# A change to a kernel

A Trainium2 kernel in raw Bass. Each change is traced through the code before it is run; then its result is given, and at the end why.

## The inputs

From the reference program:

~~~python
kernel_name = 'mk_hybrid_d2_jaxref_r8_0c78fb'
~~~

The reference program's inputs, by name, type and shape:

~~~text
L0_attn_a_x: float32 [4, 512, 128]
L0_attn_a_Wq: float32 [4, 128, 128]
L0_attn_a_Wk: float32 [4, 128, 128]
L0_attn_a_Wv: float32 [4, 128, 128]
L0_attn_a_Wo: float32 [4, 128, 128]
L0_attn_a_bo: float32 [4, 128]
L0_attn_a_ln1_g: float32 [4, 128]
L0_attn_a_ln1_b: float32 [4, 128]
L0_attn_a_W1: float32 [4, 128, 512]
L0_attn_a_b1: float32 [4, 512]
L0_attn_a_W2: float32 [4, 512, 128]
L0_attn_a_b2: float32 [4, 128]
L0_attn_a_ln2_g: float32 [4, 128]
L0_attn_a_ln2_b: float32 [4, 128]
L0_attn_b_w_attn: float32 [128, 384]
L0_attn_b_w_proj: float32 [128, 128]
L0_attn_b_embk: float32 [128, 8]
L0_attn_b_embv: float32 [128, 8]
L0_ffn_Wg: float32 [128, 8]
L0_ffn_bg: float32 [8]
L0_ffn_We: float32 [8, 128, 128]
L0_ffn_be: float32 [8, 128]
L1_attn_a_Wq: float32 [128, 128]
L1_attn_a_bq: float32 [128]
L1_attn_a_Wk: float32 [128, 128]
L1_attn_a_bk: float32 [128]
L1_attn_a_Wv: float32 [128, 128]
L1_attn_a_bv: float32 [128]
L1_attn_a_Wo: float32 [128, 128]
L1_attn_a_bo: float32 [128]
L1_attn_a_rel_k_emb: float32 [257, 8]
L1_attn_a_rel_v_emb: float32 [257, 8]
L1_attn_b_Wq: float32 [128, 128]
L1_attn_b_bq: float32 [128]
L1_attn_b_Wk: float32 [128, 128]
L1_attn_b_bk: float32 [128]
L1_attn_b_Wv: float32 [128, 128]
L1_attn_b_bv: float32 [128]
L1_attn_b_k_kernel: float32 [128, 256]
L1_attn_b_k_D: float32 [128]
L1_attn_b_ssm_kernel: float32 [128, 256]
L1_attn_b_D: float32 [128]
L1_attn_b_Wo: float32 [128, 128]
L1_attn_b_bo: float32 [128]
L1_ffn_wqkv: float32 [2, 128, 1536]
L1_ffn_q_scale: float32 [2, 64]
L1_ffn_k_scale: float32 [2, 64]
L1_ffn_wo: float32 [2, 512, 128]
L1_ffn_ln_g: float32 [2, 128]
L1_ffn_ln_b: float32 [2, 128]
L1_ffn_w1: float32 [2, 128, 682]
L1_ffn_b1: float32 [2, 682]
L1_ffn_w2: float32 [2, 341, 128]
L1_ffn_b2: float32 [2, 128]
~~~

## The kernel

This version passes the check below. Parts that the changes do not touch are left out, as marked.

~~~python
from contextlib import ExitStack
import concourse.bass as bass
from concourse import mybir
F32 = mybir.dt.float32
F32R = mybir.dt.float32r
ALU = mybir.AluOpType
ACT = mybir.ActivationFunctionType
AX = mybir.AxisListType
P = 128
C = 4
T = 512
NT = T // P
BANKS = 8
# ... lines 14 to 18 left out
HEADS_R, D_R, QG = 16, 8, 8
GROUPS = T // QG
TILES = C * GROUPS
CHUNKS = TILES // 4
# ... lines 23 to 29 stand in the diff
EV_LO, EV_W = 2 * P, 3 * P
SEG, NEAR_W = 3 * P + QG, 6 * P + QG
EXPERTS = 8
DEPTH_W, HEADS_W, D_W, WIN = 2, 8, 64, 64
# ... lines 34 to 37 left out
def columns(parts):
    at, out = 0, {}
    for name, width in parts:
        out[name] = (at, width)
        at += width
# ... lines 43 to 52 stand in the diff
WE, WE_W = columns([("experts", EXPERTS * P), ("gate", EXPERTS), ("be", P), ("bg", EXPERTS)])
WR, WR_W = columns([("q", 128), ("k", 128), ("v", 128), ("o", 128), ("bq", 1), ("bk", 1), ("bv", 1), ("bo", 1)])
WW, WW_W = columns([
# ... lines 56 to 63 left out
    def __init__(self, kind, n, k, load, stream, norm, updated, shift, affine, rotations, weighed, c=0, w=0, i=0, half=0, which=0, conv=0,
                 x="", pt=0, hp=0, src="", via="", dst="", gain=None, table=None, name="", u=0, tile=None):
# ... lines 66 to 68 left out
        self.affine, self.rotations, self.weighed = affine, rotations, weighed
        self.c, self.w, self.i = c, w, i
        self.half, self.which, self.conv = half, which, conv
        self.x, self.pt, self.hp = x, pt, hp
        self.src, self.via, self.dst = src, via, dst
# ... lines 74 to 115 left out
    banks, before, newest = [], [], [-1] * BANKS
    state = {"tile": 0, "stream": 0, "load": -1, "pool": range(BANKS)}
    lane_norm, lane_shift, lane_stream = [-1] * C, [-1] * C, [0] * C
    def add(kind, load=None, **more):
# ... lines 120 to 394 left out
        self.which, self.G, self.g = which, G, G % BATCH
        self.at = which * TILES + G
        self.batch = G // BATCH
# ... lines 398 to 405 left out
def hybrid_network(nc, ins, scratch, out):
    plan, released, bank_of, tile_before = make_plan()
    ctx = ExitStack()
    with ctx:
        def sb(name, shape, dtype=F32):
            return ctx.enter_context(nc.sbuf_tensor(name, shape, dtype))
        sems = {}
        def sem(name):
            if name not in sems:
                sems[name] = ctx.enter_context(nc.semaphore(name))
            return sems[name]
        bank = [ctx.enter_context(nc.psum_tensor(f"bank{b}", [P, T], F32)) for b in range(BANKS)]
# ... lines 418 to 423 left out
        shifted = sb("shifted", [P, C, T])
        const = sb("const", [P, CONST_W])
        slots = [sb(f"slot{s}", [P, SLOT]) for s in range(2)]
        with nc.sbuf_tensor("table", [P, 8192], F32) as table:
# ... lines 428 to 431 left out
        exact = sb("exact", [P, EXACT_W], F32R)
# ... lines 433 to 437 left out
        def carve(*shape):
            size = 1
            for s in shape:
                size *= s
            a = place[0][:, cursor[0]:cursor[0] + size]
            cursor[0] += size
            assert cursor[0] <= place[1], cursor[0]
            if len(shape) == 1:
                return a
            names = "abcde"[:len(shape)]
            return a.rearrange(f"p ({' '.join(names)}) -> p {' '.join(names)}",
                               **{n: s for n, s in zip(names[1:], shape[1:])})
# ... lines 450 to 453 left out
        PA = carve(3, LOC, 256)
        TA = carve(2, 2, T)
# ... lines 456 to 460 left out
        CN = carve(2, NB_A, LOC, 2, DH_A)
# ... lines 462 to 470 left out
        GL, GE, GG = carve(16, 8), carve(16, 8), carve(16, 8)
# ... lines 472 to 477 left out
        cursor[0] = 0
        place = [low, LOW]
# ... lines 480 to 486 stand in the diff
        cursor[0], place = 0, [halves, WORK_W - LOW]
        A4, AX4 = carve(2, 2, T), carve(2, 2, T)
        B4 = carve(2, T)
        EK_HI, EK_LO = carve(ET_W), carve(ET_W)
        place = [work, WORK_W]
        key_table = work[:, LOW + 2048:LOW + 2048 + ET_W]
# ... lines 493 to 497 left out
        at = WR_W + 2048 + T
# ... lines 499 to 501 left out
        PR = [PR3[:, 0], PR3[:, 1], PR3[:, 2], slots[1][:, WR_W + 2048:WR_W + 2048 + T]]
# ... lines 503 to 507 left out
        PW = carve(3, 4, 256)
# ... lines 509 to 515 left out
        rotary = table[:, 6144:8192].rearrange("p (a t) -> p a t", a=4)
# ... lines 517 to 524 left out
        inverse_dft = table[:, NT * 2 * DFT:NT * 2 * DFT + 2 * FT * T].rearrange("p (a t) -> p a t", a=2 * FT)
        token_io = squared[:, :, :].rearrange("p c (a f) -> p c a f", a=NT)
        token_out = centered[:, :, :].rearrange("p c (a f) -> p c a f", a=NT)
# ... lines 528 to 533 stand in the diff
            a, w = table_[name]
            s = slots[step.load % 2]
            return s[:, a + lo:a + lo + (w if width is None else width)]
# ... lines 537 to 544 stand in the diff
            return bank[bank_of[k]]
        block = ctx.enter_context(nc.Block())
        def source_ready(eng, s, c):
# ... lines 548 to 553 left out
        def reached(eng, name, count):
            if not isinstance(count, int) or count > 0:
                eng.wait_ge(sem(name), count)
        def score_columns(t):
            return t.nk * P if t.which or t.g < 4 else (t.nk - 1) * P + (t.g + 1) * QG
        def core_steps(which):
            for T_ in range(0, STEPS, 2):
                def st(work_, lag, T_=T_):
                    if 0 <= T_ - lag < TILES:
                        work_(Tile(which, T_ - lag))
                yield T_, st
        def batch_after(T_, lag):
            k, rest = divmod(T_ - lag, BATCH)
            return k if rest == 0 and 0 <= k < BATCHES else None
# ... lines 568 to 572 left out
        def _(sp):
# ... lines 574 to 577 left out
            def tables(s):
                if s.which < 2:
                    w = s.which
                    if w == 1:
                        sp.wait_ge(sem("r_head_copied"), BATCHES)
                        sp.wait_ge(sem("r_key_halves"), 2)
# ... lines 584 to 586 left out
                    if w == 0:
                        sp.dma_start(ET8[0:D_R, first:first + rows], embk).then_inc(sem("embk_loaded"), 16)
                    else:
                        for at in (P - 1, SEG + QG - 1):
                            sp.dma_start(ET8[0:D_R, at:at + rows], embk).then_inc(sem("embk_loaded"), 16)
                    sp.dma_start(padded[0:first, :], bc(embv[0:1, :], [first, D_R])).then_inc(sem("embv_padded"), 16)
                    sp.dma_start(padded[first:first + rows, :], embv).then_inc(sem("embv_padded"), 16)
# ... lines 594 to 597 left out
                    if w == 1:
                        sp.dma_start(VT, bass.AP(padded.tensor, EV_LO * D_R, [[4 * D_R, P], [D_R, 4], [1, D_R]])).then_inc(sem("embv_staged"), 16)
                        sp.dma_start(end_left, bass.AP(padded.tensor, 0, [[0, P], [1, D_R]])).then_inc(sem("embv_staged"), 16)
                        sp.dma_start(end_right, bass.AP(padded.tensor, (2 * T - 2) * D_R, [[0, P], [1, D_R]])).then_inc(sem("embv_staged"), 16)
                        relative = scratch[0]
                        sp.wait_ge(sem("embv_relative"), 2)
# ... lines 604 to 606 left out
                        sp.wait_ge(sem("embk_near"), 1)
                    else:
                        sp.wait_ge(sem("embk_widened"), 3)
                    wide = ET_W if w == 0 else NEAR_W
# ... lines 611 to 619 left out
                    else:
                        sp.wait_ge(sem("embv_relative_kept"), 32)
# ... lines 622 to 626 left out
                else:
                    sp.wait_ge(sem("r_head_copied"), 2 * BATCHES)
                    sp.dma_start(table[:, 6144:8192], ins["rotary"]).then_inc(sem("rotary_loaded"), 16)
                    sp.dma_start(table[:, 0:6144], ins["dft"]).then_inc(sem("dft_loaded"), 16)
            def weights(s):
                if s.load >= 2:
                    sp.wait_ge(sem("stream_done"), stage_ends[s.load - 2])
                src = ins["w" + s.name]
                sp.dma_start(slots[s.load % 2][:, 0:src.shape[1]], src).then_inc(sem(f"slot{s.load % 2}_loaded"), 16)
            def w_rotate(s):
                sp.wait_ge(sem("w_sin"), s.n + 1)
                step = D_W // 2
                for a in range(0, P, step):
                    to = a ^ step
                    sp.dma_start(R2[to:to + step, s.n % 3, :], RS[a:a + step, s.n % 3, :]).then_inc(sem(f"w_swapped{s.n % 3}"), 16)
            def enter(s):
                x = ins["x"][s.c].rearrange("(a p) f -> p a f", p=P)
                sp.dma_start(token_io[:, s.c], x).then_inc(sem(f"x_loaded{s.c}"), 16)
            def leave(s):
                sp.wait_ge(sem("token_out_done"), s.n + 1)
# ... lines 647 to 652 stand in the diff
                if s.kind == "w_rotate" and s.load + 1 in loads and loads[s.load + 1] not in order:
                    order.append(loads[s.load + 1])
                if s.kind in ("weights", "tables", "leave", "w_rotate") and s not in order:
# ... lines 656 to 658 left out
            sp.wait_ge(sem("out_written"), 16 * C)
        @block.tensor
        def _(pe):
# ... lines 662 to 666 left out
            def mm(o, l, r, start=True, stop=True):
                return pe.matmul(o, l, r, start=start, stop=stop)
# ... lines 669 to 680 left out
            def norm_mean(s):
                source_ready(pe, s, s.c)
                mm(take(s.k)[:, :], k_("mean"), streams[s.src][:, s.c, :]).then_inc(tile_full, 1)
            def norm_scale(s):
                pe.wait_ge(sem("norm_squared"), s.n + 1)
                mm(take(s.k)[:, :], k_("mean"), squared[:, s.c, :]).then_inc(tile_full, 1)
# ... lines 687 to 697 left out
            def a_context(s):
# ... lines 699 to 706 left out
                for u in range(1, NB_A):
                    dst = o[0:64, (u - 1) * 65:u * 65]
# ... lines 709 to 771 left out
            def gate(s):
                o = take(s.k)
                for c in range(C):
                    pe.wait_ge(sem("norm_done"), C * s.norm + c + 1)
                    for a in range(NT):
                        dst = o[:, (c * NT + a) * 8:(c * NT + a + 1) * 8]
# ... lines 778 to 808 left out
            def core(s):
# ... lines 810 to 813 left out
                pe.wait_ge(sem("r_constants"), 1)
# ... lines 815 to 821 left out
                def spread(t):
                    if t.g % 4 == 0:
# ... lines 824 to 828 left out
                        rows_ = A4 if s.which == 0 else AX4
                        for half in range(2):
                            to = QG * D_R * (1 - half)
# ... lines 832 to 843 left out
                def scores(t):
# ... lines 845 to 856 left out
                                  start=False, stop=(half == 1 and s.which == 1))
                    if s.which == 0:
                        last = mm(o[:, (t.nk - 1) * P:t.nk * P], exact_("causal_query"),
# ... lines 860 to 866 stand in the diff
                        last = pe.transpose(o[:, b * P:(b + 1) * P], PR[t.G % 4][:, b * P:(b + 1) * P], ident)
                    last.then_inc(sem("r_turned"), 1)
                def embedded(t):
                    pe.wait_ge(sem("r_turn_copied"), t.at + 1)
                    reached(pe, "r_chosen", t.at - 1)
                    o = bank[4 + t.G % 2]
# ... lines 873 to 876 left out
                    for j, b in enumerate(blocks):
                        apart, first = b - t.block + 1, (P - QG - QG * t.g) * D_R
                        if b < 0:
                            rows_ = k_("zeros")
                        elif s.which and t.block < 2:
                            rows_ = near_right[apart][:, first:first + QG * D_R]
                        else:
                            rows_ = value_table[:, P * D_R * apart + first:P * D_R * apart + first + QG * D_R]
                        for part in range(2):
                            to = 64 * (j % 2) + 32 * part
                            own = slice(QG // 2 * (1 - part), QG // 2 * (2 - part))
                            by_head = o[to:to + 32, 0:P].rearrange("p (h q) -> p h q", h=HEADS_R)
                            last = mm(by_head[:, :, own], rows_[:, 32 * part:32 * part + 32],
# ... lines 890 to 895 stand in the diff
                        return
                    lane, block = divmod(k, NT)
                    nk = NT if s.which else block + 1
                    two = sorted((2 * k % 3, (2 * k + 1) % 3))
                    moving = PT[:, two[0]:two[1] + 1:two[1] - two[0]]
# ... lines 901 to 907 stand in the diff
                                      start=((b, i) == steps[0]), stop=((b, i) == steps[-1]))
                        if (b, i) == steps[-1]:
                            last.then_inc(sem("r_values"), 1)
                def fold(T_):
                    for half, lag in enumerate(FOLDS[s.which]):
                        k = batch_after(T_, lag)
                        if k is None:
                            continue
                        pe.wait_ge(sem("r_chosen"), base + BATCH * k + QG * (half + 1))
# ... lines 917 to 923 left out
                        else:
                            pe.wait_ge(sem("r_diagonal"), min(CHUNKS * 2, CHUNKS + (T_ - 4) // 4 + 1))
                            reached(pe, "r_position_copied", 4 * folds_before(s.which, T_))
                            for i in range(4):
                                for to in range(C):
                                    last = mm(bank[6][32 * to:32 * to + 32, 0:64], k_("fold")[:, 32 * i:32 * i + 32],
                                              WB[:, half, C * i + to, :], start=(i == 0), stop=(i == 3))
                        last.then_inc(sem("r_folded"), 1)
                for T_, st in core_steps(s.which):
                    st(scores, SCORES)
                    st(scores, SCORES - 1)
# ... lines 935 to 940 stand in the diff
                    values(T_ + 1)
                    fold(T_)
                pe.wait_ge(sem("r_head_copied"), BATCHES * (s.which + 1))
                if s.which:
                    pe.wait_ge(sem("r_position_added"), 2 * BATCHES)
            def r_out(s):
                o = take(s.k)[:, :]
                mm(o, wt(s, WR, "o"), centered[:, s.c, :]).then_inc(tile_full, 1)
            def w_rotate(s):
                pe.wait_ge(sem("shift_done"), C * s.shift + s.c + 1)
                mm(take(s.k)[:, :], wt(s, WW, s.x, s.pt * P, P), shifted[:, s.c, :]).then_inc(tile_full, 1)
            def w_length(s):
                pe.wait_ge(sem("w_squared"), s.n + 1)
                mm(take(s.k)[:, :], k_("pair_ones"), SQW[:, s.which, :]).then_inc(tile_full, 1)
            def w_value(s):
                mm(take(s.k)[:, :], shifted[:, s.c, s.i * P:(s.i + 1) * P], wt(s, WW, "v")).then_inc(tile_full, 1)
            def w_scores(s):
                pe.wait_ge(sem("w_scaled"), 8 * (s.n // 8) + 2 * s.hp + 2)
                banks = [take(s.k + a) for a in range(2)]
                for u in range(2):
                    i = s.i + u
                    lo = 0 if i else WIN
                    for a in range(2):
                        rows_ = slice(D_W * a, D_W * a + D_W)
# ... lines 965 to 1071 left out
        def _(act):
# ... lines 1073 to 1075 left out
            def copy(dst, src):
                return act.activation(dst, src, ACT.Identity)
# ... lines 1078 to 1106 left out
            def a_turn(s):
                i = s.i % 2
                src, dst = full(s.k), TA[:, i, 0, :]
                if s.w:
                    copy(dst, src[:, :]).then_inc(sem("a_turned_act"), 1)
# ... lines 1112 to 1114 left out
            def a_heads(s):
                act.wait_ge(sem("a_valued"), (NT - 1) * (s.n + 1))
                copy(AT, tile_of(s.tile.k)[:, :]).then_inc(sem("a_heads"), 1)
# ... lines 1118 to 1126 left out
            def gate_turn(s):
                for c in range(C):
                    copy(GST[0:8, c * T:(c + 1) * T], full(s.k + c)[0:8, :]).then_inc(sem("gate_turned"), 1)
# ... lines 1130 to 1144 left out
            def core(s):
                def turned(t):
                    act.wait_ge(sem("r_turned"), t.at + 1)
                    m = t.G // QG
                    if t.G % QG == 0 and m >= 3:
                        act.wait_ge(sem("r_values"), BATCHES * s.which + (m - 3) // 2 + 1)
                    copy(PT[:, t.slot, 0:t.nk, :, t.cols].rearrange("p b h q -> p b q h"),
                         bank[2 + t.G % 2][:, 0:t.nk * P].rearrange("p (b q h) -> p b q h", b=t.nk, q=QG))\
                        .then_inc(sem("r_turn_copied"), 1)
                def exps(t):
# ... lines 1155 to 1166 stand in the diff
                full(s.k)
                act.activation(SQW[:, s.which, :], tile_of(s.k)[:, :], ACT.Square).then_inc(sem("w_squared"), 1)
            def w_length(s):
# ... lines 1170 to 1176 left out
            def w_value(s):
                copy(VW[:, s.c % 2, s.i, :], full(s.k)[:, :]).then_inc(sem("w_v_copied"), 1)
            def w_exps(s):
                small = small_w[:, s.n % 4]
                for u in range(2):
                    lo = 64 if s.i + u else P
                    for a in range(2):
                        row = PW[:, s.n % 3, 2 * u + a, lo:256]
                        one = 2 * u + a
                        act.wait_ge(sem("w_scored"), 4 * s.n + one + 1)
# ... lines 1187 to 1191 left out
            def w_turn(s):
                copy(*turned_columns(s, 0, full(s.k))).then_inc(sem("w_turned_act"), 1)
            def w_heads(s):
                act.wait_ge(sem("w_valued"), s.n + 1)
                copy(AW[:, s.hp, :], tile_of(s.tile.k)[:, :]).then_inc(sem("w_heads_copied"), 1)
# ... lines 1197 to 1201 left out
            def h_kernels(s):
                act.wait_ge(tile_full, s.k + 1)
                copy(KNT[:, :, 0:TAPS], tile_of(s.k)[:, :].rearrange("p (a t) -> p a t", a=2)).then_inc(sem("h_taps"), 1)
                for v in range(2):
                    for part in range(2):
                        copy(SPEC[:, v, part, :], full(s.k + 1 + 2 * v + part)[:, 0:DFT]).then_inc(sem("h_spectra"), 1)
            def h_project(s):
                act.activation(KH[:, s.c, :], full(s.k)[:, :], ACT.Identity, bias=wt(s, WH, "bk")).then_inc(sem("h_projected"), 1)
                act.activation(VH[:, s.c, :], full(s.k + 1)[:, :], ACT.Identity, bias=wt(s, WH, "bv")).then_inc(sem("h_projected"), 1)
                act.activation(QH[:, s.c, :], full(s.k + 2)[:, :], ACT.Identity, bias=wt(s, WH, "bq")).then_inc(sem("h_projected"), 1)
            def h_turn(s):
                copy(KTH[:, s.n % 2, :, :].rearrange("p a t -> p (a t)"), full(s.k)[:, :]).then_inc(sem("h_turned"), 1)
            def h_forward(s):
                for part in range(2):
                    copy(XH[:, s.n % 2, part, :], full(s.k + part)[:, 0:DFT]).then_inc(sem("h_transformed"), 1)
# ... lines 1217 to 1226 left out
        def _(dve):
            chain = [0]
            def link(instruction):
                chain[0] += 1
                instruction.then_inc(sem("vector_chain"), 1)
                dve.wait_ge(sem("vector_chain"), chain[0])
# ... lines 1233 to 1235 left out
            def tables(s):
                if s.which == 2:
                    return
                if s.which == 0:
                    lo, hi = T - P, T
                    dve.wait_ge(sem("embk_loaded"), 16)
                    dve.tensor_copy(ET8[:, 0:lo], bc(ET8[:, lo:lo + 1], [D_R, lo])).then_inc(sem("embk_widened"), 1)
# ... lines 1243 to 1245 left out
                    link(dve.tensor_tensor(ET8[:, lo:2 * T - 1], ET8[:, lo:2 * T - 1], bc(ET8[:, 0:1], [D_R, 2 * T - 1 - lo]), ALU.subtract))
                    dve.memset(ET8[:, 0:lo], 0.0).then_inc(sem("embk_widened"), 1)
                    return
                dve.wait_ge(sem("embv_staged"), 48)
                row = [P, 4, D_R]
# ... lines 1251 to 1257 stand in the diff
                right, left = P - 1, SEG + QG - 1
                fills = ((right + rows, SEG, right + rows - 1), (SEG, left, left), (0, right, left), (left + rows, NEAR_W + QG - 1, left + rows - 1))
                for lo, hi, one in fills:
                    link(dve.tensor_copy(ET8[:, lo:hi], bc(ET8[:, one:one + 1], [D_R, hi - lo])))
                for lo, hi, one in ((0, right + rows, right + rows), (left, NEAR_W + QG - 1, SEG)):
                    link(dve.tensor_tensor(ET8[:, lo:hi], ET8[:, lo:hi], bc(ET8[:, one:one + 1], [D_R, hi - lo]), ALU.subtract))
# ... lines 1264 to 1269 left out
            def add_residual(s, k, stream, bias=None):
                o = full(k)[:, :]
                if bias is None:
                    step = dve.tensor_tensor(stream[:, s.c, :], o, stream[:, s.c, :], ALU.add)
                else:
                    step = dve.scalar_tensor_tensor(out=stream[:, s.c, :], in0=o, scalar=bias, in1=stream[:, s.c, :],
# ... lines 1276 to 1285 left out
            def norm_scale(s):
                dst = streams[s.dst][:, s.c, :]
# ... lines 1288 to 1292 left out
                else:
                    dve.tensor_tensor(dst, centered[:, s.c, :], squared[:, s.c, :], ALU.mult).then_inc(sem("norm_done"), 1)
# ... lines 1295 to 1298 left out
            def a_project(s):
                b = s.c % 2
                dve.wait_ge(sem("a_rounded"), 2 * s.n + 1)
                dve.scalar_tensor_tensor(out=Q_BOTH[:, b, :], in0=whole_words(Q_HI[:, b, :]), scalar=k_("low_rows"),
                                         in1=full(s.k)[:, :], op0=ALU.mult, op1=ALU.add).then_inc(sem("a_q_split"), 1)
# ... lines 1304 to 1326 left out
            def a_context(s):
# ... lines 1328 to 1330 left out
                own = CN[0:64, s.c % 2, 1:8, :, 1, :]
# ... lines 1332 to 1353 left out
            def a_weigh(s):
                dve.wait_ge(sem("a_exp"), s.n + 1)
                dve.reciprocal(small_a[:, 8 + s.i % 4, 0:LOC], small_a[:, 4 + s.i % 4, 0:LOC]).then_inc(sem("a_inverted"), 1)
# ... lines 1357 to 1360 left out
            def gate(s):
                v = "p (t e) -> p t e"
                wide = [P, 16, EXPERTS]
# ... lines 1364 to 1367 left out
                dve.tensor_tensor(GL, GG, bc(gmax.unsqueeze(2), wide), ALU.subtract).then_inc(sem("gate_shifted"), 1)
# ... lines 1369 to 1373 left out
                other, own = bc(GG.unsqueeze(2), square), bc(GG.unsqueeze(3), square)
# ... lines 1375 to 1377 left out
                link(dve.tensor_tensor(CEQ, CEQ, bc(k_("lower").unsqueeze(1), [P, 16, 64]), ALU.mult))
# ... lines 1379 to 1383 left out
                dve.tensor_tensor(GS, GL, bc(gsum2.unsqueeze(2), wide), ALU.mult).then_inc(sem("gate_done"), 1)
            def expert(s):
                if s.half == 0 and s.c == 0:
                    dve.wait_ge(sem("gate_done"), s.n // (2 * C) + 1)
                for e in range(EXPERTS):
                    for a in range(2):
# ... lines 1390 to 1393 left out
                        if e == 0:
                            step = dve.tensor_scalar(acc, o, share, None, ALU.mult)
                        else:
                            dve.wait_ge(sem("expert_scaled"), 16 * s.n + 2 * (e - 1) + a + 1)
                            step = dve.scalar_tensor_tensor(out=acc, in0=o, scalar=share, in1=acc, op0=ALU.mult, op1=ALU.add)
                        step.then_inc(sem("expert_scaled"), 1)
            def expert_out(s):
# ... lines 1401 to 1408 stand in the diff
                dve.tensor_tensor(EK_LO, key_table, whole_words(EK_HI), ALU.subtract).then_inc(sem("r_key_halves"), 1)
            def r_project(s):
                if s.which == 0:
# ... lines 1412 to 1417 stand in the diff
                link(dve.tensor_copy(QR_HI[:, s.c, :].bitcast(F32R), whole))
                dve.tensor_tensor(QR_LO[:, s.c, :], whole, QR_HI[:, s.c, :], ALU.subtract).then_inc(sem("r_q_copied"), 1)
                dve.wait_ge(sem("r_keys_copied"), C * s.which + s.c + 1)
                scalar, op = (float(D_R) ** -0.5, ALU.mult) if s.which == 0 else (wt(s, WR, "bk"), ALU.add)
# ... lines 1422 to 1433 stand in the diff
                    if t.G % QG == 0:
                        reached(dve, "r_folded", 2 * BATCHES * s.which + 2 * (t.batch - 1) + half + 1 if t.batch else 0)
                    dve.tensor_tensor(WB[:, half, :, t.cols], bank[4 + t.G % 2][:, 0:P].rearrange("p (h q) -> p h q", h=HEADS_R),
                                      k_("own_query").rearrange("p (h q) -> p h q", h=HEADS_R), ALU.mult)\
                        .then_inc(sem("r_chosen"), 1)
# ... lines 1439 to 1450 left out
                def position_copy(T_):
                    for half, lag in enumerate(FOLDS[s.which]):
                        k = batch_after(T_, lag + 2)
                        if s.which == 0 or k is None:
                            continue
                        dve.wait_ge(sem("r_folded"), 2 * BATCHES + folds_before(s.which, T_))
                        if k == 0 and half == 0:
                            dve.wait_ge(sem("r_heads_cleared"), 1)
# ... lines 1459 to 1467 stand in the diff
                        dve.scalar_tensor_tensor(out=heads, in0=PH[rows_, :, :], scalar=EVC[rows_, side:side + 1], in1=heads,
                                                 op0=ALU.add, op1=ALU.add).then_inc(sem("r_position_added"), 1)
                        dve.wait_ge(sem("r_position_added"), folds_before(1, T_))
                def head_copy(T_):
                    k = batch_after(T_, VALUES + QG)
# ... lines 1473 to 1499 stand in the diff
                t = 0 if s.x == "q" else 2
                if s.n == 0:
                    dve.wait_ge(sem("rotary_loaded"), 16)
                reached(dve, "w_scaled", s.n - 2)
                dve.wait_ge(sem("w_squared"), s.n + 1)
                dve.scalar_tensor_tensor(out=R1[:, s.n % 3, :], in0=full(s.k)[:, :], scalar=wt(s, WW, s.x + "s"),
                                         in1=rotary[:, t, :], op0=ALU.mult, op1=ALU.mult).then_inc(sem("w_cos"), 1)
                dve.scalar_tensor_tensor(out=RS[:, s.n % 3, :], in0=full(s.k)[:, :], scalar=wt(s, WW, s.x + "s"),
                                         in1=rotary[:, t + 1, :], op0=ALU.mult, op1=ALU.mult).then_inc(sem("w_sin"), 1)
            def w_scale(s):
                dve.wait_ge(sem("w_added"), s.n + 1)
                dve.wait_ge(sem("w_inverse"), s.n + 1)
                dve.scalar_tensor_tensor(out=(QW if s.x == "q" else KW)[:, s.pt, :], in0=RNW[:, s.which, :], scalar=1e12,
                                         in1=R1[:, s.n % 3, :], op0=ALU.min, op1=ALU.mult).then_inc(sem("w_scaled"), 1)
            def w_scores(s):
                small = small_w[:, s.n % 4]
                banks = [full(s.k + a) for a in range(2)]
                for u in range(2):
                    lo = 64 if s.i + u else P
                    for a in range(2):
                        one = 2 * u + a
# ... lines 1521 to 1527 left out
            def w_weigh(s):
                dve.wait_ge(sem("w_exp"), s.n + 1)
                dve.reciprocal(small_w[:, s.n % 4, 8:12], small_w[:, s.n % 4, 4:8]).then_inc(sem("w_inverted"), 1)
            def w_out(s):
                add_residual(s, s.k, inner)
            def w_mlp(s):
                for j in range(HT_W):
                    o = full(s.k + 2 * j + 1)[:, :]
                    dve.wait_ge(sem("w_gelu"), HT_W * s.n + j + 1)
                    dve.scalar_tensor_tensor(out=HW[:, s.n % 2, j, :], in0=o, scalar=wt(s, WW, "b1a", j, 1),
                                             in1=GW[:, s.n % 2, j, :], op0=ALU.add, op1=ALU.mult).then_inc(sem("w_gated"), 1)
# ... lines 1539 to 1567 left out
        def _(pool):
# ... lines 1569 to 1594 left out
            def gate(s):
                if s.n == 0:
                    pool.wait_ge(sem("value_table"), 32)
                    rows_ = value_table.rearrange("p (x d) -> p x d", d=D_R)
                    pool.tensor_tensor(rows_, rows_, bc(far_before[:, 0:D_R].unsqueeze(1), [P, EV_W, D_R]), ALU.subtract)\
                        .then_inc(sem("value_table_relative"), 1)
            def core(s):
# ... lines 1602 to 1604 left out
                def spread(t):
# ... lines 1606 to 1617 left out
                    elif s.which:
# ... lines 1619 to 1622 left out
                        wide = [P, 4 * QG, C, HEADS_R // C]
# ... lines 1624 to 1626 left out
                def lane_values(T_):
# ... lines 1628 to 1633 left out
                    if lane:
                        pool.wait_ge(sem("r_values"), BATCHES * s.which + NT * lane)
                    for i in range(4):
                        dst = VS[:, :, :, i, D_R * i:D_R * i + D_R].rearrange("p b s d -> p (b s) d")
# ... lines 1638 to 1640 left out
                        else:
                            step = pool.tensor_tensor(dst, src, bc(far_before[:, 0:D_R].unsqueeze(1), [P, 4 * NT, D_R]), ALU.add)
# ... lines 1643 to 1649 left out
            def a_weigh(s):
                lo = 0 if s.w else P
                pool.wait_ge(sem("a_inverted"), s.n + 1)
                row = PA[:, s.i % 3, :, lo:256]
                pool.tensor_tensor(row, row, bc(small_a[:, 8 + s.i % 4, 0:LOC].unsqueeze(2), [P, LOC, 256 - lo]), ALU.mult)\
                    .then_inc(sem("a_weighed"), 1)
            def w_weigh(s):
                pool.wait_ge(sem("w_inverted"), s.n + 1)
                row = PW[:, s.n % 3, :, 64:256]
                pool.tensor_tensor(row, row, bc(small_w[:, s.n % 4, 8:12].unsqueeze(2), [P, 4, 192]), ALU.mult).then_inc(sem("w_weighed"), 1)
# ... lines 1660 to 1670 left out
            for s in plan:
                if s.kind in parts:
                    parts[s.kind](s)
# ... lines 1674 to 1687 stand in the diff
    put("spread_mask", p[:, None] // D_R == np.arange(HEADS_R)[None, :])
    x = np.arange(192)[None, :]
    put("repeat", (p[:, None] % D_R == x % D_R) & (x // 64 == 1))
    put("diag_query", p[:, None] % 64 // D_R == p[None, :] // HEADS_R)
    put("causal_query", p[:, None] == p[None, :] // HEADS_R)
    x = np.arange(2 * P - QG)[None, :]
# ... lines 1694 to 1713 left out
    rotary = np.stack([cos * scale, sin * scale, cos / scale, sin / scale], 1).reshape(P, 4 * T).astype(np.float32)
    theta = np.pi * (np.arange(DFT) + 0.5) / DFT
    turn = np.arange(T)[:, None] * theta[None, :]
    forward = np.concatenate([np.cos(turn), -np.sin(turn)], 1).reshape(NT, P, 2 * DFT).transpose(1, 0, 2)
# ... lines 1718 to 1724 stand in the diff
    def pack(name, names, width, parts):
        a = np.zeros((P, width), np.float32)
        for key, value in parts.items():
            at, w = names[key]
            value = value.reshape(value.shape[0], -1)
# ... lines 1730 to 1794 left out
~~~

## The check

Each version is built for the chip and then run in the instruction-level simulator with its race detector on. The run must end, and the outputs must be finite and agree with the reference within bounds. A version can fail by a data race, a semaphore race, a deadlock, NaN or inf, wrong values, a read of memory that it has not written, or a refusal by the build. The simulator fills memory that was never written with NaN and refuses most reads of bytes that still belong to an earlier tile.

## Change 1, to the kernel above

~~~diff
--- before.py
+++ after.py
@@ -23,7 +23,7 @@
 BATCH = 16
 BATCHES = TILES // BATCH
 SCORES, TURN, EMBED, CHOSEN = 6, 8, 10, 12
-FOLDS, VALUES = ((24, 26), (18, 26)), 24
+FOLDS, VALUES, INVERSE = ((24, 26), (24, 26)), 24, 22
 STEPS = TILES + BATCH + 2
 assert STEPS % 2 == 0
 ET_W = 2 * T - QG
@@ -43,10 +43,10 @@
     return out, at
 CONST, CONST_W = columns([
     ("ident", 128), ("mean", 128), ("ones", 128), ("pair_ones", 128), ("own_query", 128), ("fold", 128),
-    ("zeros", 64), ("spread_mask", 16), ("repeat", 192), ("causal_query", 128), ("causal_rows", 248), ("diag_query", 128), ("local_mask", 256),
-    ("low_rows", 1), ("swap_mask", 64), ("window_mask", 192), ("linear_mask", 64), ("lower", 64), ("eps", 4)])
-EXACT_W = sum(CONST[name][1] for name in ("repeat", "causal_query", "causal_rows"))
-WORK_W, LOW = 23328, 16168
+    ("zeros", 64), ("spread_mask", 16), ("diag_query", 128), ("local_mask", 256),
+    ("head_rows", 128), ("swapped_rows", 128), ("row_query", 8), ("low_rows", 1), ("swap_mask", 64), ("window_mask", 192), ("linear_mask", 64), ("lower", 64), ("eps", 4)])
+EXACT, EXACT_W = columns([("repeat", 192), ("causal_query", 128), ("causal_rows", 248)])
+WORK_W, LOW = 23776, 16616
 WA, WA_W = columns([
     ("q_loc", 128), ("k_loc", 128), ("qkv", 256), ("o", 128), ("w1", HID_A), ("w2", HID_A),
     ("bo", 1), ("g1", 1), ("b1n", 1), ("b1", 4), ("b2", 1), ("g2", 1), ("b2n", 1)])
@@ -480,7 +480,8 @@
         QR_HI, QR_LO = squared, inner
         VR = normed[:, :, :].rearrange("p c (a f) -> p c a f", a=NT)
         PR3 = carve(3, T)
-        NBR, RSR, RIR = carve(4), carve(8), carve(8)
+        NBR, RSR, RIR = carve(4), carve(2, BATCH), carve(BATCH)
+        SPREAD_INVERSE, INVERSE_SUMS = carve(P), carve(2, P)
         VS = carve(NT, 4, 4, 32)
         PT = carve(3, NT, HEADS_R, QG * QG)
         PH, EVC = carve(C, 64), carve(3)
@@ -528,6 +529,7 @@
         def k_(name):
             a, w = CONST[name]
             return const[:, a:a + w]
+        exact_staged = shifted[:, :, :].rearrange("p c t -> p (c t)")[:, 0:EXACT_W]
         ident = k_("ident")
         eps_col = k_("eps")
         def wt(step, table_, name, lo=0, width=None):
@@ -537,8 +539,8 @@
         def bc(ap, shape):
             return ap.broadcast_to(shape)
         def exact_(name):
-            a, w = CONST[name]
-            return exact[:, a - CONST["repeat"][0]:a - CONST["repeat"][0] + w]
+            a, w = EXACT[name]
+            return exact[:, a:a + w]
         def whole_words(ap):
             return ap.bitcast(F32)
         def tile_of(k):
@@ -647,6 +649,7 @@
                 sp.dma_start(out[s.c].rearrange("(a p) f -> p a f", p=P), token_out[:, s.c])\
                     .then_inc(sem("out_written"), 16)
             sp.dma_start(const[:, :], ins["const"]).then_inc(sem("const_loaded"), 16)
+            sp.dma_start(exact_staged, ins["exact"]).then_inc(sem("exact_loaded"), 16)
             order = [s for s in plan if s.kind == "enter"] + [s for s in plan if s.kind == "weights"][:2]
             loads = {s.load: s for s in plan if s.kind == "weights"}
             for s in plan:
@@ -860,7 +863,7 @@
                                   exact_("causal_rows")[:, P - QG - QG * t.g:2 * P - QG - QG * t.g], start=False)
                     last.then_inc(sem("r_scores"), 1)
                 def turn(t):
-                    pe.wait_ge(sem("r_normal"), t.at + 1)
+                    pe.wait_ge(sem("r_exp"), t.at + 1)
                     reached(pe, "r_turn_copied", t.at - 1)
                     o = bank[2 + t.G % 2]
                     for b in range(t.nk):
@@ -890,6 +893,16 @@
                                       PT[:, t.slot, max(b, 0), :, t.cols][:, :, own],
                                       start=(j < 2), stop=(j + 2 >= len(blocks)))
                     last.then_inc(sem("r_embedded"), 1)
+                def inverse(T_):
+                    k = batch_after(T_, INVERSE)
+                    if k is None:
+                        return
+                    pe.wait_ge(sem("r_inverse_spread"), BATCHES * s.which + k + 1)
+                    reached(pe, "r_head_copied", BATCHES * s.which + k)
+                    last = mm(bank[7][:, P:2 * P], k_("head_rows"), SPREAD_INVERSE)
+                    if s.which:
+                        last = mm(bank[7][:, 2 * P:3 * P], k_("swapped_rows"), SPREAD_INVERSE)
+                    last.then_inc(sem("r_inverse"), 1)
                 def values(T_):
                     k, part = divmod(T_ - VALUES, BATCH)
                     if not (0 <= k < BATCHES and part < QG):
@@ -901,7 +914,7 @@
                     steps = [(b, i) for b in range(nk) for i in range(4)]
                     if part == 0:
                         pe.wait_ge(sem("r_values_spread"), 4 * (C * s.which + lane) + 4)
-                        reached(pe, "r_head_copied", BATCHES * s.which + k)
+                        pe.wait_ge(sem("r_inverse_copied"), BATCHES * s.which + k + 1)
                     for b, i in steps[-(-part * len(steps) // QG):-(-(part + 1) * len(steps) // QG)]:
                         for strip in range(4):
                             last = mm(bank[7][32 * strip:32 * strip + 32, 0:P], VS[:, b, strip, i, :], moving[:, :, b, 4 * strip + i, :],
@@ -935,6 +948,7 @@
                     st(spread, SCORES - 2)
                     st(turn, TURN)
                     st(turn, TURN - 1)
+                    inverse(T_)
                     st(embedded, EMBED)
                     st(embedded, EMBED - 1)
                     values(T_)
@@ -1155,12 +1169,21 @@
                     act.wait_ge(sem("r_max"), t.at + 1)
                     n = score_columns(t)
                     act.activation(PR[t.G % 4][:, 0:n], bank[t.G % 2][:, 0:n], ACT.Exp, bias=NBR[:, t.G % 4:t.G % 4 + 1],
-                                   accum_out=RSR[:, t.G % 8:t.G % 8 + 1]).then_inc(sem("r_exp"), 1)
+                                   accum_out=RSR[:, t.batch % 2, t.g:t.g + 1]).then_inc(sem("r_exp"), 1)
+                def inverse(T_):
+                    k = batch_after(T_, INVERSE)
+                    if k is None:
+                        return
+                    act.wait_ge(sem("r_inverse"), BATCHES * s.which + k + 1)
+                    reached(act, "r_head_copied", BATCHES * s.which + k)
+                    copy(INVERSE_SUMS[:, 0:1 + s.which, :], bank[7][:, P:(2 + s.which) * P].rearrange("p (a t) -> p a t", a=1 + s.which))\
+                        .then_inc(sem("r_inverse_copied"), 1)
                 for T_, st in core_steps(s.which):
                     st(exps, SCORES)
                     st(exps, SCORES - 1)
                     st(turned, TURN)
                     st(turned, TURN - 1)
+                    inverse(T_)
             def w_rotate(s):
                 if s.c == 0 and s.pt == 0 and s.x == "q":
                     act.wait_ge(sem("norm_done"), C * (s.norm + 1))
@@ -1251,7 +1274,7 @@
                 dve.tensor_tensor(VT_LEFT, VT, bc(end_left.unsqueeze(1), row), ALU.subtract).then_inc(sem("embv_relative"), 1)
                 dve.tensor_tensor(VT_RIGHT, VT, bc(end_right.unsqueeze(1), row), ALU.subtract).then_inc(sem("embv_relative"), 1)
                 for a, end in enumerate((end_left, end_right)):
-                    link(dve.tensor_tensor(PH[:, 0, 0:D_R], end, k_("repeat")[:, 64:64 + D_R], ALU.mult))
+                    link(dve.tensor_tensor(PH[:, 0, 0:D_R], end, whole_words(exact_("repeat"))[:, 64:64 + D_R], ALU.mult))
                     link(dve.tensor_reduce(out=EVC[:, a:a + 1], in_=PH[:, 0, 0:D_R], axis=AX.X, op=ALU.add))
                 dve.wait_ge(sem("embk_loaded"), 48)
                 rows = 2 * P + 1
@@ -1401,8 +1424,8 @@
                 add_residual(s, s.k, outer)
             def r_tables(s):
                 if s.which == 0:
-                    a = CONST["repeat"][0]
-                    dve.tensor_copy(exact[:, :], const[:, a:a + EXACT_W]).then_inc(sem("r_constants"), 1)
+                    dve.wait_ge(sem("exact_loaded"), 16)
+                    dve.tensor_copy(exact[:, :], exact_staged).then_inc(sem("r_constants"), 1)
                 dve.wait_ge(sem("key_table"), 16 * 2 * QG * (s.which + 1))
                 dve.tensor_copy(EK_HI, key_table).then_inc(sem("r_key_halves"), 1)
                 dve.wait_ge(sem("r_key_halves"), 2 * s.which + 1)
@@ -1412,6 +1435,7 @@
                     whole = full(s.k)[:, :]
                 else:
                     if s.c == 0:
+                        link(dve.tensor_tensor(EVC[:, 0:2], EVC[:, 0:2], bc(wt(s, WR, "bv"), [P, 2]), ALU.add))
                         dve.tensor_scalar(EVC[:, 2:3], wt(s, WR, "bq"), float(D_R) ** -0.5, None, ALU.mult).then_inc(sem("r_bias_scaled"), 1)
                     dve.wait_ge(sem("r_q_whole"), s.c + 1)
                     whole = centered[:, s.c, :]
@@ -1422,12 +1446,16 @@
                 dve.scalar_tensor_tensor(out=KR_LO[:, s.c, :], in0=tile_of(s.k + 1)[:, :], scalar=scalar,
                                          in1=whole_words(KR_HI[:, s.c, :]), op0=op, op1=ALU.subtract).then_inc(sem("r_keys_split"), 1)
             def core(s):
-                def normal(t):
-                    inverse = RIR[:, t.G % 8:t.G % 8 + 1]
-                    row = PR[t.G % 4][:, 0:score_columns(t)]
-                    dve.wait_ge(sem("r_exp"), t.at + 1)
-                    link(dve.reciprocal(inverse, RSR[:, t.G % 8:t.G % 8 + 1]))
-                    dve.tensor_scalar(row, row, inverse, None, ALU.mult).then_inc(sem("r_normal"), 1)
+                def inverse(T_):
+                    k = batch_after(T_, INVERSE)
+                    if k is None:
+                        return
+                    dve.wait_ge(sem("r_exp"), s.which * TILES + BATCH * (k + 1))
+                    reached(dve, "r_inverse", BATCHES * s.which + k)
+                    link(dve.reciprocal(RIR, RSR[:, k % 2, :]))
+                    wide = [P, BATCH, QG]
+                    dve.tensor_tensor(SPREAD_INVERSE.rearrange("p (t q) -> p t q", q=QG), bc(RIR.unsqueeze(2), wide),
+                                      bc(k_("row_query").unsqueeze(1), wide), ALU.mult).then_inc(sem("r_inverse_spread"), 1)
                 def chosen(t):
                     half = t.G // QG % 2
                     dve.wait_ge(sem("r_embedded"), t.at + 1)
@@ -1459,9 +1487,12 @@
                         lane, block = divmod(k, NT)
                         to = block * P + 64 * half
                         rows_ = slice(32 * lane, 32 * lane + 32)
+                        dve.wait_ge(sem("r_inverse_copied"), BATCHES + k + 1)
+                        dve.wait_ge(sem("r_head_copied"), BATCHES + sum(VALUES + QG + BATCH * one < T_ for one in range(BATCHES)))
                         for one in range(C):
-                            copied = dve.tensor_copy(PH[rows_, one, :], bank[6][32 * one:32 * one + 32, 0:64])
-                            copied.then_inc(sem("r_position_copied"), 1)
+                            own = slice(32 * one, 32 * one + 32)
+                            dve.tensor_tensor(PH[rows_, one, :], bank[6][own, 0:64], INVERSE_SUMS[own, 1, 64 * half:64 * half + 64], ALU.mult)\
+                                .then_inc(sem("r_position_copied"), 1)
                         dve.wait_ge(sem("r_position_copied"), 4 * folds_before(1, T_))
                         side = 0 if block >= 2 else 1
                         heads = centered[rows_, :, to:to + 64]
@@ -1473,27 +1504,30 @@
                     if k is None:
                         return
                     dve.wait_ge(sem("r_values"), BATCHES * s.which + k + 1)
+                    dve.wait_ge(sem("r_inverse_copied"), BATCHES * s.which + k + 1)
                     if s.which == 0:
                         dve.wait_ge(sem("r_folded"), 2 * k + 2)
                     lane, block = divmod(k, NT)
                     places = [(0, 0, P)] if halves_of(k)[0] == 0 else [(0, 64, 64), (64, 0, 64)]
                     for to, src, n in places:
                         dst, o = centered[:, lane, block * P + to:block * P + to + n], bank[7][:, src:src + n]
+                        weigh = INVERSE_SUMS[:, 0, to:to + n]
                         if s.which == 0:
-                            last = dve.tensor_copy(dst, o)
+                            last = dve.tensor_tensor(dst, o, weigh, ALU.mult)
                         else:
-                            last = dve.scalar_tensor_tensor(out=dst, in0=o, scalar=wt(s, WR, "bv"), in1=dst, op0=ALU.add, op1=ALU.add)
+                            weighed = PH.rearrange("p a q -> p (a q)")[:, to:to + n]
+                            link(dve.tensor_tensor(weighed, o, weigh, ALU.mult))
+                            last = dve.tensor_tensor(dst, dst, weighed, ALU.add)
                     last.then_inc(sem("r_head_copied"), 1)
                 for T_, st in core_steps(s.which):
                     st(chosen, CHOSEN)
                     st(chosen, CHOSEN - 1)
                     position_copy(T_)
                     head_copy(T_)
+                    inverse(T_)
                     st(maxima, SCORES)
                     st(maxima, SCORES - 1)
-                    st(normal, SCORES)
                     st(diagonal, SCORES - 2)
-                    st(normal, SCORES - 1)
             def r_out(s):
                 add_residual(s, s.k, outer, wt(s, WR, "bo") if s.which else None)
             def w_rotate(s):
@@ -1674,14 +1708,18 @@
 def shape_constants():
     import numpy as np
     p = np.arange(P)
-    const = np.zeros((P, CONST_W), np.float32)
+    const, exact = np.zeros((P, CONST_W), np.float32), np.zeros((P, EXACT_W), np.float32)
     def put(name, a):
-        at, w = CONST[name]
-        const[:a.shape[0], at:at + w] = a
+        whole, (at, w) = (const, CONST[name]) if name in CONST else (exact, EXACT[name])
+        whole[:a.shape[0], at:at + w] = a
     put("ident", np.eye(P))
     put("mean", np.full((P, P), 1.0 / P))
     put("ones", np.ones((P, P)))
     put("pair_ones", p[:, None] // D_W == p[None, :] // D_W)
+    row = p[:, None] % HEADS_R
+    put("head_rows", row == p[None, :] // D_R)
+    put("swapped_rows", row == C * (p[None, :] % 32 // D_R) + p[None, :] // 32)
+    put("row_query", p[:, None] // HEADS_R == np.arange(QG)[None, :])
     put("low_rows", np.where(p[:, None] % 32 < DH_A, 0.0, -1.0))
     put("own_query", QG - 1 - p[:, None] % 64 // D_R == p[None, :] % QG)
     put("fold", (p[None, :] // 32 == p[None, :] % 32 // D_R) & (p[:, None] % D_R == p[None, :] % D_R))
@@ -1718,7 +1756,7 @@
     inverse = np.concatenate([np.cos(turn).T, -np.sin(turn).T], 0) / DFT
     inverse = inverse.reshape(2 * FT, P, T).transpose(1, 0, 2)
     dft = np.concatenate([forward.reshape(P, -1), inverse.reshape(P, -1)], 1).astype(np.float32)
-    return {"const": const, "rotary": rotary, "dft": dft}
+    return {"const": const, "exact": exact, "rotary": rotary, "dft": dft}
 def lay_out(inputs):
     import numpy as np
     arrays = {}
~~~

### Trace

1. The hunks in order.
- Constants: `FOLDS[1]` goes from (18, 26) to (24, 26); `INVERSE` = 22.
- `CONST` loses `repeat`, `causal_query`, `causal_rows` to a new `EXACT` table and gains `head_rows`, `swapped_rows`, `row_query`. `WORK_W` and `LOW` grow by 448.
- Carving: `RSR` becomes (2, 16), `RIR` 16; new `SPREAD_INVERSE` (128) and `INVERSE_SUMS` (2, 128).
- `exact_staged` is a view of the first 568 columns of `shifted`; `exact_` indexes `EXACT`.
- SP: a DMA of `ins["exact"]` into `exact_staged` at the start, semaphore `exact_loaded`.
- PE: `turn` waits on `r_exp`; new `inverse` writes `bank[7][:, 128:256]` and `[:, 256:384]`; `values` waits on `r_inverse_copied`.
- ACT: `exps` accumulates into `RSR[:, batch % 2, g]`; new `inverse` copies bank 7 to `INVERSE_SUMS`.
- DVE: `tables` reads `repeat` from `exact`; `r_tables` copies `exact_staged` to `exact`; `r_project` adds `bv` to `EVC[:, 0:2]`; `normal` is replaced by `inverse`; `position_copy` and `head_copy` multiply by `INVERSE_SUMS`.
- Host: new constants and the `exact` array.

2. Space. The carve grows by (32 − 8) + (16 − 8) + 128 + 256 = 416 words, inside the 448 added to `LOW`. `CONST` loses 568 columns and gains 264, so it shrinks by 304. The net growth is 144 words, 576 bytes a partition. `exact` keeps 192 + 128 + 248 = 568 words. The total cannot be formed from the printed lines.

3. Do the staged constants survive until they are read? The write is `sp.dma_start(exact_staged, ins["exact"])`, issued directly after the `const` load, ahead of every plan step. The only read is `dve.tensor_copy(exact[:, :], exact_staged)` in `r_tables` with `which == 0`. The staged bytes are `shifted[:, 0, 0:512]` and `shifted[:, 1, 0:56]`, the working buffer of lanes 0 and 1.

4. Where does `r_tables` stand in the plan? The plan lines are left out. The printed code does place it after earlier stages. `key_table` is `work[:, LOW + 2048:...]`, and `work` is carved again from `cursor[0] = 0` for the r stage, over the area of `PA`, `TA`, `CN` and `GL`. `r_tables` waits for `key_table`, which is loaded behind the SP `tables` step. Pool's `gate` at `s.n == 0` waits for `value_table`, so the first `tables` lies before the first gate. The DVE handlers stand in the order `a_*`, `gate`, `expert`, `r_tables`. The a stage likely runs before the copy.

5. Is `shifted` written in those stages? The plan keeps `lane_shift` and a `shift` field on every step, and `shift_done` is counted as `C * s.shift + s.c + 1`, which implies several shift rounds. The printed reads of `shifted` by that name are in `w_rotate` and `w_value`. The writer of `shifted` is left out. If a shift round precedes `r_tables`, two things follow. The only wait on `exact_loaded` is in `r_tables`, so that first engine write to `shifted[:, 0]` has no wait on the DMA's own semaphore before it. The Trainium skill, DMA: Bandwidth & Descriptors, states that only the full completion semaphore says the data landed, that completion is not FIFO per issuing engine, and that a later k = 1 DMA's semaphore says nothing about an earlier k = 16 DMA's other 15 engines. The copy would also pick up activations in place of constants. If no shift round precedes it, the DMA is ordered before later writes through `exact_loaded`, `r_constants` and the r stage. The printed lines leave this open.

6. The moved read in DVE `tables`. It is reached only for `which == 1`, after `embv_staged`. SP's side of it waits `r_head_copied >= BATCHES`, which follows core 0, whose PE side waited `r_constants`. `exact` is written before this read.

7. Bank 7, batch k, base B = 16·which. PE `inverse` runs at T_ = 22 + 16k, after `r_head_copied >= B + k`, which DVE raises at T_ = 32 + 16(k − 1) = 16 + 16k. ACT copies after `r_inverse`. PE `values` part 0 at 24 + 16k waits `r_inverse_copied >= B + k + 1`, so the ACT read has finished. `values` ends at part 7, T_ + 1 = 31 + 16k; `head_copy` reads at 32 + 16k after `r_values`. Each access is chained to the previous one. The `start=True` of `inverse` clears the bank's bits between accumulation groups only. For k = 15, `inverse` is at 262, `head_copy` at 272, and STEPS = 256 + 18 = 274 includes 272.

8. Deadlock. DVE `inverse` at 22 + 16k waits `r_exp >= 16(k + 1)`, tile 16k + 15. That tile's `exps` and `maxima` run at T_ = 16k + 20 through `SCORES - 1`, earlier in both queues. PE `inverse` needs only DVE work up to the same T_; DVE's `chosen` at T_ needs `embedded` of tiles T_ − 12 and T_ − 11, which PE issued at T_ − 2. ACT's `inverse` follows `turned`, fed by PE's `turn` before PE's `inverse`. No cycle forms.

9. `PR` without `normal`. `exps(t)` writes `PR[G % 4]`, last read by `turn(t − 4)`. At one T_, ACT runs exps of T_ − 6 and T_ − 5; one step earlier it ran `turned` of T_ − 10 and T_ − 9, which waited `r_turned`. Those are the tiles four back, so the overwrite is ordered.

10. `RSR` and `RIR`. `RSR[:, k % 2]` is rewritten by tile 16(k + 2) at T_ = 16k + 38. ACT has passed its `inverse` of batch k, which waited `r_inverse`, behind `r_inverse_spread`, behind the reciprocal. `RIR` and `SPREAD_INVERSE` are rewritten after `r_inverse >= B + k`. `INVERSE_SUMS[:, 1]` is read by `position_copy` at 26 + 16k and 28 + 16k, before `head_copy` at 32 + 16k in DVE's queue; ACT rewrites it after `r_head_copied >= B + k + 1`. That increment sits on a later DVE instruction, and `position_copy` itself waits `r_position_copied`, which closes it.

11. `PH`. `position_copy` at T_ = 26 + 16k waits for the count of `32 + 16·one < T_`, which is k; at 42 it is 1, raised at 32. `head_copy` writes `PH` after `position_copy` waited `r_position_added`. With `places` of two entries the two `weighed` ranges are disjoint. In `position_copy` each multiply has one PSUM and one SBUF input on the same partitions `own`, so no instruction gains two SBUF inputs in different quadrants.

12. Bank 6 under the new `FOLDS[1]`. Folds run at 24 and 26, copies at 26 and 28. The fold at 26 waits `r_position_copied >= 4 * folds_before(...)`; DVE's copy at 26 waits `r_folded` by the same function, whose body is left out. The order fold 24, copy 26, fold 26, copy 28 is achievable only if both counts exclude the current step, as they had to for 18, 20, 26, 28. A fold at 26 and a copy at 26 then pair properly. `r_chosen` for half 1 needs tile 16k + 15, chosen at 16k + 26, ahead of the copy.

13. `EVC`. The added `bv` is linked and follows the linked reduce in `tables` if that step precedes `r_project` of which 1; plan order is not printed.

14. Weighing. The semaphore chains of the new softmax normalisation close on printed lines. The weak access is the DMA into `shifted`, a working buffer, at kernel start, with its only wait far later in `r_tables`. Steps 4 and 5 show whole stages in between and several shift rounds. The forecast is that an early write to `shifted` meets that DMA unordered and is reported as a data race; wrong values from overwritten constants would come second.

Verdict before the run: it fails with a data race (chance of passing: 40 in 100).

### Result

The version passed the check.

## Why change 1 passed

A near version failed with a data race:

~~~text
PsumBankConflict: PSUM bank conflict (core 0): Activation READ(bank7) and the earlier PE WRITE(bank7) both use PSUM bank 7, partitions 0-31, and nothing orders them: the earlier instruction is PE instruction #2534 and engine Activation is only synchronized with PE instructions through #2521.
Prior Instruction I-4762 :  PE Matmult wait:S[r_chosen]>=8 out=[dt.float32@bank7_set:[[512, 32], [1, 64]]] in=[dt.float32@slot1_set+516:[[3211, 128], [1, 64]], dt.float32@const_set+640:[[1885, 128], [1, 32]]] start_tensor_calc=False stop_tensor_calc=False tile_size=(128, 32) tile_position=(0, 0) 
[cut]
~~~

From that version to this one:

~~~diff
--- before.py
+++ after.py
@@ -895,9 +895,9 @@
                     last.then_inc(sem("r_embedded"), 1)
                 def inverse(T_):
-                    k = batch_after(T_, INVERSE + 2)
+                    k = batch_after(T_, INVERSE)
                     if k is None:
                         return
                     pe.wait_ge(sem("r_inverse_spread"), BATCHES * s.which + k + 1)
-                    reached(pe, "r_inverse_copied", BATCHES * s.which + k)
+                    reached(pe, "r_head_copied", BATCHES * s.which + k)
                     last = mm(bank[7][:, P:2 * P], k_("head_rows"), SPREAD_INVERSE)
                     if s.which:
@@ -915,5 +915,5 @@
                     if part == 0:
                         pe.wait_ge(sem("r_values_spread"), 4 * (C * s.which + lane) + 4)
-                        reached(pe, "r_head_copied", BATCHES * s.which + k)
+                        pe.wait_ge(sem("r_inverse_copied"), BATCHES * s.which + k + 1)
                     for b, i in steps[-(-part * len(steps) // QG):-(-(part + 1) * len(steps) // QG)]:
                         for strip in range(4):
@@ -1172,5 +1172,5 @@
                                    accum_out=RSR[:, t.batch % 2, t.g:t.g + 1]).then_inc(sem("r_exp"), 1)
                 def inverse(T_):
-                    k = batch_after(T_, INVERSE + 2)
+                    k = batch_after(T_, INVERSE)
                     if k is None:
                         return
@@ -1525,8 +1525,8 @@
                     position_copy(T_)
                     head_copy(T_)
+                    inverse(T_)
                     st(maxima, SCORES)
                     st(maxima, SCORES - 1)
                     st(diagonal, SCORES - 2)
-                    inverse(T_)
             def r_out(s):
                 add_residual(s, s.k, outer, wt(s, WR, "bo") if s.which else None)
~~~

The weakest place is PSUM bank 7, which gains an Activation reader: `inverse` copies `bank[7][:, P:(2 + s.which) * P]`, while PE writes columns 0:128 of that bank. The Trainium skill, PSUM — Partial Sum Buffer, gives the rule: two engines in one bank × quadrant collide even on disjoint columns.

In the near version both `inverse` steps ran at `INVERSE + 2`, T_ = 24 for batch 0. ACT waited for `r_inverse` and `r_head_copied`, and `values` part 0 waited for `r_values_spread` and `r_head_copied`. None of these puts PE behind the copy, so PE went on into bank 7 unordered with it. The message shows this: ACT was synchronized through #2521, likely the `inverse` matmul, and #2534 wrote partitions 0-31. The message shows I-4762 waits `r_chosen>=8` and reads `const_set+640`, the `fold` constant, so it is likely the first fold of core 0 (`FOLDS[0][0]` = 24, wait 0 + 0 + 8). Its body is left out.

The line that holds is `pe.wait_ge(sem("r_inverse_copied"), BATCHES * s.which + k + 1)` in `values`. `fold(T_)` follows `values` in PE's queue and is covered too. The `r_head_copied` wait moved into PE's `inverse`, keeping its write behind DVE's read of the previous batch. Before the change ACT's `core` had no printed read of bank 7. The earlier lag without the new wait is not run; no printed wait would order it.

On a chip. No chip run of this version is shown, and a pass in the simulator leaves that open.

The trace in hindsight. Step 14 went wrong: "Steps 4 and 5 show whole stages in between and several shift rounds." Step 5 had ended "The printed lines leave this open", so the forecast rested on an assumed write to `shifted` before `r_tables`.

The printed code pointed the other way. The printed readers of `shifted` by that name are `w_rotate` and `w_value`. DVE's `w_rotate` waits for `rotary_loaded`, and SP issues that load after `sp.wait_ge(sem("r_head_copied"), 2 * BATCHES)`, so the w stage follows both r cores and thus `exact_loaded` and `r_constants`. The writer of `shifted` is left out, so this places only these reads. `DEPTH_W` = 2 likely accounts for the several rounds. The run raised no race on that DMA.

Step 7 named the closing wait for bank 7 but listed no fold among its writers; `head_copy` waiting for `r_folded` when `s.which == 0` hinted at one. The counts in steps 2 and 7 to 12 recount correctly.

To carry over. When a change adds a reader of spare columns in a PSUM bank that PE also writes, check that the next PE write to that bank waits for the reader, not only that the reader waits for its producer. When data is staged early in a working buffer, place that buffer's printed users in the plan by their waits before forecasting a race.
